# A change to a kernel

A Trainium2 kernel in raw Bass. Each change is traced through the code before it is run; then its result is given, and at the end why.

## The inputs

From the reference program:

~~~python
kernel_name = 'mk_sandwich_d1_jaxref_r8_afa092'
_drawn_inputs = setup_inputs
def setup_inputs(seed: int=0):
    np.random.seed(seed)
    _w = jnp.asarray
    def _L0_attn_setup():
        import jax, jax.numpy as jnp
        import numpy as np
        B, S, E, H = (4, 512, 128, 16)
        D = E // H
        def _phi(x):
            return jax.nn.elu(x) + 1.0
        key = jax.random.key(seed)
        k1, k2, k3 = jax.random.split(key, 3)
        x = jax.random.normal(k1, (B, S, E), dtype=jnp.float32)
        W_qkv = jax.random.normal(k2, (E, 3 * E), dtype=jnp.float32) * E ** (-0.5)
        b_qkv = jnp.zeros((3 * E,), dtype=jnp.float32)
        W_proj = jax.random.normal(k3, (E, E), dtype=jnp.float32) * E ** (-0.5)
        b_proj = jnp.zeros((E,), dtype=jnp.float32)
        return {'x': x, 'W_qkv': W_qkv, 'b_qkv': b_qkv, 'W_proj': W_proj, 'b_proj': b_proj}
    _L0_attn_in = _L0_attn_setup()
    def _L0_ffn_setup():
        import jax, jax.numpy as jnp
        import numpy as np
        EPS = 1e-05
        LN_EPS = 1e-05
        NUM_EXPERTS = 8
        TOP_K = 2
        HIDDEN = 128
        INTER = 256
        def _swiglu(x, wg, wu, wd):
            return jax.nn.silu(x @ wg) * (x @ wu) @ wd
        key = jax.random.key(seed)
        ks = jax.random.split(key, 10)
        B, S, H, I, E = (8, 512, HIDDEN, INTER, NUM_EXPERTS)
        std_h = 1.0 / np.sqrt(H)
        std_i = 1.0 / np.sqrt(I)
        return {'x': jax.random.normal(ks[0], (B, S, H), dtype=jnp.float32), 'ln_scale': jnp.ones((H,), dtype=jnp.float32), 'ln_bias': jnp.zeros((H,), dtype=jnp.float32), 'gate_w': jax.random.normal(ks[1], (E, H), dtype=jnp.float32) * 0.01, 'Wg': jax.random.normal(ks[2], (E, H, I), dtype=jnp.float32) * std_h, 'Wu': jax.random.normal(ks[3], (E, H, I), dtype=jnp.float32) * std_h, 'Wd': jax.random.normal(ks[4], (E, I, H), dtype=jnp.float32) * std_i, 'sWg': jax.random.normal(ks[5], (H, I), dtype=jnp.float32) * std_h, 'sWu': jax.random.normal(ks[6], (H, I), dtype=jnp.float32) * std_h, 'sWd': jax.random.normal(ks[7], (I, H), dtype=jnp.float32) * std_i}
    _L0_ffn_in = _L0_ffn_setup()
    _d = {'L0_attn_x': _L0_attn_in['x'], 'L0_attn_W_qkv': _L0_attn_in['W_qkv'], 'L0_attn_b_qkv': _L0_attn_in['b_qkv'], 'L0_attn_W_proj': _L0_attn_in['W_proj'], 'L0_attn_b_proj': _L0_attn_in['b_proj'], 'L0_ffn_ln_scale': _L0_ffn_in['ln_scale'], 'L0_ffn_ln_bias': _L0_ffn_in['ln_bias'], 'L0_ffn_gate_w': _L0_ffn_in['gate_w'], 'L0_ffn_Wg': _L0_ffn_in['Wg'], 'L0_ffn_Wu': _L0_ffn_in['Wu'], 'L0_ffn_Wd': _L0_ffn_in['Wd'], 'L0_ffn_sWg': _L0_ffn_in['sWg'], 'L0_ffn_sWu': _L0_ffn_in['sWu'], 'L0_ffn_sWd': _L0_ffn_in['sWd']}
    _x0 = _d['L0_attn_x']
    _d['L0_attn_x'] = jax.random.normal(jax.random.fold_in(jax.random.key(seed), 1), (8, 1024, 128), dtype=_x0.dtype)
    del _x0
    return _d
def setup_inputs(seed=0):
    import zlib
    import numpy as np
    out = dict(_drawn_inputs(seed))
    spreads = {'L0_attn_b_qkv': (0.0, 0.1),
     'L0_attn_b_proj': (0.0, 0.1),
     'L0_ffn_ln_scale': (1.0, 0.2),
     'L0_ffn_ln_bias': (0.0, 0.1)}
    factors = {}
    for name, (base, spread) in spreads.items():
        noise = np.random.default_rng([zlib.crc32(name.encode()), seed]).standard_normal(out[name].shape)
        drawn = base * np.exp(spread * noise) if base else spread * noise
        out[name] = jnp.asarray(drawn.astype(out[name].dtype))
    for name, factor in factors.items():
        out[name] = (out[name] * factor).astype(out[name].dtype)
    return out
~~~

## The kernel

This version passes the check below. Parts that the changes do not touch are left out, as marked.

~~~python
import concourse.bass as bass
from concourse import mybir
from contextlib import ExitStack
import itertools
import math
P = 128
E = 128
B, S = 8, 1024
NT = S // P
HEADS, D = 16, 8
INTER = 256
IC = INTER // P
NE = 8
TOK = B * S
W = 2 * P
CAP = TOK + W
ROW = E + 16
QU = 8
HALF = QU // 2
YB = 4
MIX = 4
LISTS = 6
N1 = LISTS * QU
N2 = 24
TABLE = N1 + N2
UNITS = TABLE - 1
# ... lines 27 to 30 left out
TILES = 2
WSLOTS = 4
RING = 4
X_AHEAD = 3
DOWN_AFTER = 2
SLOTS_C = 4
# ... lines 37 to 40 left out
PER_STEP = len(ORDER)
PLAIN_STEP = B + 1
PLAIN = (PLAIN_STEP - MIX) * PER_STEP
# ... lines 44 to 51 stand in the diff
L_X1_OF_SLOT = {7: range(0, 2), 8: range(2, 4), 9: range(4, 6), 10: range(6, 7), 11: range(7, 8)}
FIRST = 5
FIRST_DONE = N1 + NE
SECOND_DONE = 64
LN_EPS = 1e-5
# ... lines 57 to 83 left out
L_U_OF_SLOT = 4
XN_OF_SLOT = {3: range(0, 1), 4: range(1, 3), 5: range(3, 4), 6: range(4, 6), 7: range(6, 7), 8: range(7, 8)}
FIRST_XNORM = 4
# ... lines 87 to 97 stand in the diff
L_RANK_SLOT = 7
W_WEIGHTS_AT = (0, 1, 2, 3, 4)
L_WEIGHTS_AT = (68, 69, 70, 71, 81)
# ... lines 101 to 123 left out
def program(nc, x, w_qkv, b_qkv, w_proj, b_proj, ln_scale, ln_bias, gate_w, wg, wu, wd, swg, swu, swd, out):
# ... lines 125 to 131 left out
    routed_dram = nc.dram_tensor("routed_dram", (2 * TOK + PADS, E), f32, kind="Internal").ap()
    routed_v = routed_dram[0:2 * TOK, :].rearrange("(b p t) f -> b p (t f)", b=B, p=P)
    ctx = ExitStack()
    with ctx:
        def sb(name, shape, dt=f32):
            return ctx.enter_context(nc.sbuf_tensor(name, shape, dt))
        def pb(name):
            return ctx.enter_context(nc.psum_tensor(name, [P, 512], f32))
        def sem(name):
            return ctx.enter_context(nc.semaphore(name))
# ... lines 142 to 147 left out
        ident = sb("ident", [P, P])
# ... lines 149 to 177 left out
        xn = sb("xn", [P, NT, ROW])
# ... lines 179 to 184 left out
        v1 = sb("v1", [P, NT, ROW])
# ... lines 186 to 192 left out
        st_r = [sb(f"st_r{i}", [P, 2 * NT, 6]) for i in range(2)]
        sum_a, gap_a, mean_a = (sb(f"{i}_a", [P, NT]) for i in ("sum", "gap", "mean"))
        sum_r, gap_r, mean_r, var_r = (sb(f"{i}_r", [P, 2 * NT]) for i in ("sum", "gap", "mean", "var"))
        ve_a, nt_a, r_a = (sb(f"{i}_a", [P, NT]) for i in ("ve", "nt", "r"))
# ... lines 197 to 199 left out
        ve = sb("ve", [P, 2 * NT])
        nt_ = sb("nt_", [P, 2 * NT])
# ... lines 202 to 237 left out
        done = sb("done", [P, NE])
# ... lines 239 to 259 left out
        before_i = sb("before_i", [P, GROUPS], i32)
        unit_pack = sb("unit_pack", [P, GROUPS], i32)
        unit_ef = sb("unit_ef", [P, TABLE])
# ... lines 263 to 271 stand in the diff
        bank_h = [pb("bank_h0"), pb("bank_h1")]
        ring = [bank_g[0], bank_h[0], bank_g[1], bank_h[1]]
        gate_banks, up_banks = [bank_g[0], bank_p[0]], [bank_h[0], bank_p[1]]
        row_banks, y_banks = [bank_g[1], bank_t[0]], [bank_h[1], bank_t[1]]
        alone_row_banks, alone_y_banks = [bank_g[1], bank_p[0]], [bank_h[1], bank_p[1]]
# ... lines 277 to 281 left out
        w_in = [sem(f"w_in{i}") for i in range(WSLOTS)]
# ... lines 283 to 290 left out
        xnT_sb, q_exp, kv_exp, uT_sb, r_done = sem("xnT_sb"), sem("q_exp"), sem("kv_exp"), sem("uT_sb"), sem("r_done")
        xbT_sb = sem("xbT_sb")
        ssilu, sy_sb = sem("ssilu"), sem("sy_sb")
# ... lines 294 to 300 stand in the diff
        dve = sem("dve")
        sp_passed = sem("sp_passed")
        dve_passed, pool_passed = sem("dve_passed"), sem("pool_passed")
# ... lines 304 to 308 left out
        pads_ready, table_ready = sem("pads_ready"), sem("table_ready")
        res_ready = sem("res_ready")
        lane_out = [sem("lane_out0"), sem("lane_out1"), sem("lane_out2"), sem("lane_out3")]
        pads_in = sem("pads_in")
        xb_in = [sem(f"xb_in{i}") for i in range(QU)]
        y_out = [[sem(f"y_out{i}_{t}") for t in range(TILES)] for i in range(YB)]
# ... lines 315 to 321 stand in the diff
        def is_int(b):
            return isinstance(b, int)
        def w_unit(i):
            return wgu[0][:, i % WSLOTS, :]
        def pair(b):
            places = [work[:, 1 + 2 * i:3 + 2 * i, :].rearrange("p a n -> p (a n)") for i in range(2)]
            places += [pad_rows[:, :, :].rearrange("p e n -> p (e n)")[:, 0:2 * NT * E], u_rows_[:, :, :, :].rearrange("p a t n -> p (a t n)")[:, 0:2 * NT * E]]
            return places[b % SLOTS_C].rearrange("p (t c n) -> p t c n", c=2, n=E)
        def kept(b, a, z):
            return keep[:, ds(b, 1), a:z].rearrange("p b n -> p (b n)")
        def u_bank(i):
            return bank_t[1 - i]
# ... lines 334 to 345 left out
        def sy_bank(m, half):
            return alone_y_banks[half] if m == B - 1 else y_banks[0]
        def kv_bank(f, i):
            return (bank_g[0], bank_h[0], bank_p[0], bank_p[1])[i] if f >= MIX else bank_p[i % 2]
        def down_block(i):
            if i < IC:
                return swdn[:, i * E:(i + 1) * E]
            return wdn[:, (i - IC) // IC, (i - IC) % IC * E:((i - IC) % IC + 1) * E]
        scaled = wgu[1][:, :, :].rearrange("p e n -> p (e n)").rearrange("p (c n) -> p c n", n=E)
        def sum_banks(b):
            return ((bank_g[1], bank_t[0]), (bank_g[0], bank_p[0]), (bank_h[0], bank_p[1]))[b - SUMMED]
        def order(j):
            return ORDER if j + MIX < B else L_ORDER
        def slot_of(n):
            if n >= PLAIN_UNIT:
                return PLAIN + n - PLAIN_UNIT
            j, i = divmod(n, QU)
            return j * PER_STEP + [at for at, what in enumerate(order(j)) if what == "e"][i]
        def slots_of(step):
            j, shared, unit = step - MIX, 0, (step - MIX) * QU
            for i, what in enumerate(order(j) if step < PLAIN_STEP else ("e",) * QU):
# ... lines 367 to 370 left out
                else:
                    yield k, None, (shared // 2, shared % 2)
                    shared += 1
        def own_ring(m):
            return 0 <= m < MIX - 1
        def has(b):
            return 0 <= b < B
        block = ctx.enter_context(nc.Block())
        @block.sync
        def _(sp):
            def load_x(b):
                if b >= 2:
                    sp.wait_ge(x_loaded[b % 2], 16 * (b // 2))
                sp.dma_start(kept(b, 0, NT * E), x_v[b, :, :]).then_inc(x_loaded[b % 2], 16)
# ... lines 385 to 412 left out
            for b in range(4, B):
                if b == 4:
                    sp.wait_ge(spare_in, 16)
                if b == B - 2:
                    sp.wait_ge(w_out, 32)
                load_x(b)
            def load_weights(n):
                e = sp.value_load(unit_ei[0:1, n:n + 1], min_val=0, max_val=NE - 1)
                sp.dma_start(w_unit(n), wgu_dram[ds(e, 1), :, :].rearrange("e p n -> p (e n)")).then_inc(w_in[n % WSLOTS], 16)
            def load_unit(n):
                i = n % QU
                row = sp.value_load(unit_row[0:1, n:n + 1], min_val=0, max_val=SLOTS - W)
                sp.dma_start(xb[i // HALF][:, TILES * (i % HALF):TILES * (i % HALF) + TILES, :],
                             slots_dram[ds(row, W), :].rearrange("(p t) n -> p t n", t=TILES)).then_inc(xb_in[i], 16)
            def load_pads(experts):
                sp.wait_ge(pads_ready, 1)
                for e in experts:
                    row = sp.value_load(pad_i[0:1, e:e + 1], min_val=0, max_val=NE * CAP - W)
                    sp.dma_start(slots_dram[ds(row, W), :].rearrange("(p t) n -> p (t n)", t=TILES),
# ... lines 432 to 443 stand in the diff
            def store_last():
                mid = NT // 2 * E
                for i, (a, z) in enumerate(((0, mid), (mid, 2 * mid))):
                    sp.wait_ge(res_ready, B + i)
                    sp.dma_start(out_v[B - 1, :, a:z], kept(B - 1, a, z)).then_inc(stored, 16)
            def rows_landed(batches):
                for lane in lane_out:
                    sp.wait_ge(lane, 16 * (2 * NT // LANES) * batches)
            def y_landed(units):
                for place in range(YB):
                    for done in y_out[place]:
                        sp.wait_ge(done, 16 * len([n for n in range(units) if n // HALF % YB == place]))
            sp.wait_ge(table_ready, 1)
            sp.wait_ge(w_out, 32)
            for n in range(WSLOTS):
                load_weights(n)
# ... lines 460 to 472 stand in the diff
                for half in range(2):
                    if j < LISTS and i == (ROWS_AT if j < LISTS - 1 else LAST_ROWS_AT)[half]:
                        sp.wait_ge(table_ready, j + 2)
                        sp.wait_ge(yi_sb, 2 * j + half + 1)
                        if j == LISTS - 1:
                            sp.wait_ge(pads_in, 16 * NE)
                        rows_landed(min(j + 3, B))
                        for at in range(half * HALF, half * HALF + HALF):
                            load_unit((j + 1) * QU + at)
                if N1 <= n < UNITS - QU:
# ... lines 483 to 485 left out
                if n == C_LOAD_AT[0]:
                    y_landed(FIRST_DONE)
                if n in C_LOAD_AT:
                    load_pair(C_LOAD_AT.index(n))
            y_landed(SECOND_DONE)
            for b in range(SUMMED, B - 1):
# ... lines 492 to 497 left out
            sp.wait_ge(stored, 16 * (B + 1))
        @block.gpsimd
        def _(pool):
            g = nc.gpsimd
            n = [0]
            def link(ins):
                n[0] += 1
                ins.then_inc(setup, 1)
# ... lines 506 to 543 left out
            def scatter(k, i):
# ... lines 545 to 547 left out
                at = k * 2 * NT + i
                if at >= LANES:
                    pool.wait_ge(lane_out[i % LANES], 16 * (at // LANES))
                g.indirect_dma_start(slots_dram, bass.IndirectOffsetOnAxis(ap=slot_i[k % 2][:, c * NT + t:c * NT + t + 1], axis=0),
                                     u_row[k % 2][:, t, :], None).then_inc(lane_out[i % LANES], 16)
            def scatter_y(n):
# ... lines 554 to 556 left out
                for t in range(TILES):
                    pool.wait_ge(y_sb, TILES * n + t + 1)
                    at = TILES * k + t
                    g.indirect_dma_start(routed_dram, bass.IndirectOffsetOnAxis(ap=yi[:, h % (2 * YB), at:at + 1], axis=0), yb[h % YB][:, at, :], None).then_inc(y_out[h % YB][t], 16)
# ... lines 561 to 575 left out
        def _(pe):
            mm = nc.tensor.matmul
            pe.wait_ge(consts, 1)
            def gate_sums():
                pe.wait_ge(setup_ps, 1)
                mm(bank_h[0][:, 0:NE], ones[:, :], gate_s[:, :], start=True, stop=True)
                mm(bank_h[0][:, NE:2 * NE], ln_bi_w[:, :], gate_t[:, :], start=True, stop=True).then_inc(setup_ps, 1)
            def attn(k, uses):
                pe.wait_ge(kvm_sb, of(k, 1, 1))
                pe.wait_ge(pq_sb, of(k, 2, 2))
                for i in uses:
# ... lines 587 to 593 left out
                    sums = bank_p[i % 2][:, :].rearrange("p (h n) -> p h n", h=2)[:, :, E:E + HEADS]
                    mm(sums, ones_bf[:, 0:P], eps_z[:, :, :], start=False, stop=True).then_inc(attn_ps, 1)
            def transpose_xn(f, halves=range(2)):
                pe.wait_ge(xn_act, of(f, 1, 1))
                for i in halves:
# ... lines 599 to 610 left out
                    for t in range(4 * i, 4 * i + 4):
                        last = nc.tensor.transpose(bank_t[i][:, (t % 4) * P:(t % 4 + 1) * P], xn[:, t, 0:E], ident[:, :])
# ... lines 613 to 625 left out
            def keys_values(f, uses):
                for i in uses:
# ... lines 628 to 637 left out
                    for h in range(2):
# ... lines 639 to 641 left out
                        last = mm(o, xnT[:, t * P:(t + 1) * P], wqkv[:, E:3 * E], start=False, stop=True)
                    last.then_inc(kv_ps, 1)
            def sums(f):
                for t in range(NT):
                    if t % 2 == 0:
                        pe.wait_ge(pk_sb, of(f, 4, t // 2 + 1))
                    last = mm(bank_t[0][:, 0:E + 1], pk[:, t, :], v1[:, t, 0:E + 1], start=t == 0, stop=t == NT - 1)
# ... lines 649 to 697 left out
            def ranks(m):
# ... lines 699 to 703 left out
                for t in range(1, NT + 1):
                    last = mm(o[:, t * NE:(NT + 1) * NE], ones_bf[:, 0:P], oh[:, 0:(NT + 1 - t) * NE], start=False, stop=t == NT)
# ... lines 706 to 733 left out
            def group_experts():
                at = {i: 3 * (i if i >= 0 else QU + 2 + i) for i in range(-2, QU)}
                number = pe.snap(pack_reg, min_val=0, max_val=(1 << 3 * (QU + 2)) - 1)
                return {i: ((number >> at[i]) & (NE - 1)).with_bounds(min_val=0, max_val=NE - 1) for i in at}
            def transpose_x(n):
# ... lines 739 to 741 left out
                for t in range(TILES):
                    last = nc.tensor.transpose(row_bank(n)[:, t * P:(t + 1) * P], xb[n % QU // HALF][:, TILES * (n % HALF) + t, 0:E], ident[:, :])
                last.then_inc(xbT_ps, 1)
            def gate_up(k, n):
                pe.wait_ge(w_in[n % WSLOTS], 16 * (n // WSLOTS) + 16)
                pe.wait_ge(xbT_sb, n + 1)
                f = MIX + k // PER_STEP
                for bank, which, ready, read in ((gate_bank(k), 0, gate_ps, silu), (up_bank(k), 1, up_ps, hid_sb)):
# ... lines 750 to 753 left out
                    for c in range(IC):
                        last = mm(bank[:, c * W:(c + 1) * W], w_unit(n)[:, which * INTER + c * P:which * INTER + (c + 1) * P], xbT[:, n % RING, :], start=True, stop=True)
                    last.then_inc(ready, 1)
            def shared_gate_up(k, m, half, c):
                pe.wait_ge(uT_sb, 2 * m + half + 1)
                for bank, which, ready, read in ((gate_bank(k), 0, gate_ps, silu), (up_bank(k), 1, up_ps, hid_sb)):
                    pe.wait_ge(read, k)
                    mm(bank[:, :], swgu[:, which * INTER + c * P:which * INTER + (c + 1) * P], uT[:, half * 512:(half + 1) * 512], start=True, stop=True).then_inc(ready, 1)
            read_of = {}
            def y_bank_read(bank, done, count):
                if bank.name in read_of:
                    pe.wait_ge(*read_of[bank.name])
                read_of[bank.name] = done, count
            def down(n, e):
# ... lines 768 to 770 left out
                for t in range(TILES):
                    for c in range(IC):
                        last = mm(y_bank(n)[:, t * E:(t + 1) * E], hid[:, k % RING, c * W + t * P:c * W + (t + 1) * P],
                                  wdn[:, ds(e, 1), c * E:(c + 1) * E].rearrange("p e n -> p (e n)"), start=c == 0, stop=c == IC - 1)
                last.then_inc(y_ps, 1)
            def shared_down(k, m, half):
                pe.wait_ge(hid_sb, k + 1)
                y_bank_read(sy_bank(m, half), sy_sb, 2 * m + half + 1)
                for t in range(4):
                    for c in range(IC):
                        last = mm(sy_bank(m, half)[:, t * E:(t + 1) * E], hid[:, (k - 1 + c) % RING, t * P:(t + 1) * P], swdn[:, c * E:(c + 1) * E], start=c == 0, stop=c == IC - 1)
                last.then_inc(sy_ps, 1)
            def mixed(s):
                m, first = s - 1, (s - MIX) * QU
# ... lines 785 to 788 left out
                if not has(s):
                    pe.wait_ge(att_sb, 4 * B)
# ... lines 791 to 799 left out
                def down_of(i):
                    k_, n_, piece_ = slots[i]
# ... lines 802 to 855 left out
            pe.wait_ge(att_sb, 4 * B)
            pe.wait_ge(uT_sb, 2 * B)
            pe.wait_ge(rank_read, B)
            load_pack(LISTS - 1)
# ... lines 860 to 865 left out
            for n in range(PLAIN_UNIT, N1):
                plain(LISTS - 1, n, e)
            load_pack(LISTS)
            for i in range(X_AHEAD):
                transpose_x(N1 + i)
            for n in range(N1, UNITS):
                if n % QU == 0:
                    e = group_experts()
                plain(n // QU, n, e)
                if n % QU == PACK_AT and n // QU + 1 < GROUPS:
                    load_pack(n // QU + 1)
# ... lines 877 to 892 stand in the diff
        @block.scalar
        def _(act):
            A = nc.scalar.activation
            def xnT_of(f, halves=range(2)):
                for i in halves:
                    act.wait_ge(xnT_ps, of(f, 2, i + 1))
                    A(xnT[:, i * 512:(i + 1) * 512], bank_t[i][:, :], ACT.Copy).then_inc(xnT_sb, 1)
            def exps_q(f):
                for i in range(2):
                    act.wait_ge(q_ps, of(f, 2, i + 1))
                    A(q_e[:, i, :], bank_p[i][:, :], ACT.Exp, bias=minus1[:, 0:1]).then_inc(q_exp, 1)
            def exps_kv(f, uses):
                for i in uses:
# ... lines 906 to 909 left out
                    A(v1[:, 2 * i:2 * i + 2, 0:E], o[:, :, E:2 * E], ACT.Copy)
                    A(k_e[:, i % 2, :, :], o[:, :, 0:E], ACT.Exp, bias=minus1[:, 0:1]).then_inc(kv_exp, 1)
            def silu_of(k):
                act.wait_ge(gate_ps, k + 1)
                A(act_g[k % (RING if k >= PLAIN else 2)], gate_bank(k)[:, :], ACT.Silu).then_inc(silu, 1)
            def u_of(k, par):
                act.wait_ge(norm_done, of(k, 1, 3))
                for t in range(NT // 2, NT):
                    ins = A(u_row[par][:, t, 0:E], kept(k, t * E, (t + 1) * E), ACT.Identity, bias=nb_r[par][:, t:t + 1], scale=r_r[par][:, NT + t:NT + t + 1])
                ins.then_inc(u_act, 1)
            def xn_of(f, par, tiles):
                act.wait_ge(norm_done, of(f, 1, 1))
                for t in tiles:
                    ins = A(xn[:, t, 0:E], kept(f, t * E, (t + 1) * E), ACT.Identity, bias=nb_r[par][:, NT + t:NT + t + 1], scale=r_r[par][:, 2 * NT + t:2 * NT + t + 1])
                if t == (NT - 1 if f else NT // 2 - 1):
                    ins.then_inc(xn_act, 1)
            def x1_of(k, tiles):
                act.wait_ge(u_dve, k + 1)
                for t in tiles:
                    x1 = kept(k, t * E, (t + 1) * E)
                    ins = A(x1, x1, ACT.Identity, bias=kept(k, 2 * NT * E + t, 2 * NT * E + t + 1))
                if t == NT - 1:
                    ins.then_inc(x1_shifted, 1)
            def centring():
                for part in range(1 + NE):
# ... lines 935 to 937 left out
                    for i in blocks:
                        ins = A(scaled[:, i, :], down_block(i), ACT.Copy, scale=-1.0 / E, accum_out=means[:, i:i + 1])
                    ins.then_inc(mean_taken, 1)
                    yield
                    act.wait_ge(mean_taken, part + 1)
                    for i in blocks:
                        ins = A(down_block(i), down_block(i), ACT.Identity, bias=means[:, i:i + 1])
                    ins.then_inc(centred, 1)
                    yield
            centre = centring()
            def router_exp(m):
                act.wait_ge(r_ready, of(m, 1, 1))
                A(r_exp[:, :, :], r_in[:, :, :], ACT.Exp).then_inc(r_done, 1)
            def uT_of(k, i):
# ... lines 952 to 954 left out
                A(uT[:, i * 512:(i + 1) * 512], u_bank(i)[:, :], ACT.Copy).then_inc(uT_sb, 1)
# ... lines 956 to 979 left out
            def shared(m, par, stage):
                half = 1 if stage in (3, 5, 6) else 0
                k = par * 2 + half
                if stage in (0, 2, 3, 5):
                    c = 1 if stage in (2, 5) else 0
                    act.wait_ge(sgate_ps, of(m, 4, 2 * half + c + 1))
                    if m or half:
                        act.wait_ge(shid_sb, of(m, 4, 2 * half + c - 1))
                    A(act_s[:, c, :], ring[(k + 2 * c) % 4][:, :], ACT.Silu).then_inc(ssilu, 1)
                if stage in (4, 6):
                    act.wait_ge(sy_ps, of(m, 2, half + 1))
                    A(kept(m, (NT + 4 * half) * E, (NT + 4 * half + 4) * E), ring[k % 4][:, :], ACT.Copy).then_inc(sy_sb, 1)
# ... lines 992 to 995 left out
            for rows in (spare_rows, pad_rows[:, :, :]):
                A(rows.rearrange("p e n -> p (e n)"), minus1[:, 0:1].to_broadcast([P, n_zero]), ACT.Copy, scale=0.0).then_inc(zero_rows, 1)
# ... lines 998 to 1001 left out
            def x_of(n):
                act.wait_ge(xbT_ps, n + 1)
                A(xbT[:, n % RING, :], row_bank(n)[:, 0:W], ACT.Copy).then_inc(xbT_sb, 1)
            def y_of(n):
                h, k = n // HALF, n % HALF
                act.wait_ge(y_ps, n + 1)
                if k == 0 and h >= YB:
                    for done in y_out[h % YB]:
                        act.wait_ge(done, 16 * HALF * (h // YB))
                for t in range(TILES):
                    at = TILES * k + t
                    A(yb[h % YB][:, at, :], y_bank(n)[:, t * E:(t + 1) * E], ACT.Copy, scale=yw[:, h % (2 * YB), at:at + 1]).then_inc(y_sb, 1)
            def sy_of(m, half):
                act.wait_ge(sy_ps, 2 * m + half + 1)
                A(kept(m, (NT + 4 * half) * E, (NT + 4 * half + 4) * E), sy_bank(m, half)[:, :], ACT.Copy).then_inc(sy_sb, 1)
            def mixed(s):
                m, first = s - 1, (s - MIX) * QU
# ... lines 1019 to 1032 left out
                def down_read(i):
                    _, n_, piece_ = slots[i]
# ... lines 1035 to 1038 left out
                for i, (k, n, piece) in enumerate(slots):
# ... lines 1040 to 1046 left out
                    if n is not None and n + MIX_AHEAD < first + QU:
# ... lines 1048 to 1056 left out
                        down_read(i - DOWN_AFTER)
                    if has(s + 1) and i in XN_OF_SLOT:
                        xn_of(s + 1, (s + 1) % 2, XN_OF_SLOT[i])
# ... lines 1060 to 1091 stand in the diff
                y_of(PLAIN_UNIT - DOWN_AFTER + i)
            for i in range(X_AHEAD):
                x_of(PLAIN_UNIT + i)
            for n in range(PLAIN_UNIT, N1):
                plain(n, N1)
            for i in range(X_AHEAD):
# ... lines 1098 to 1120 stand in the diff
            v = nc.vector
            base, n = [0], [0]
            def inc(ins):
                n[0] += 1
                ins.then_inc(dve, 1)
                return n[0]
            def wait(k=None):
                dv.wait_ge(dve, base[0] + (n[0] if k is None else k))
            def link(ins):
                inc(ins)
                wait()
            def rsqrt(dst, var, t):
                k = inc(v.tensor_scalar(dst.bitcast(i32), var.bitcast(i32), -0.5, float(0x5f3759df), ALU.mult, ALU.add))
                yield
                wait(k)
                k = inc(v.tensor_tensor(t, dst, dst, ALU.mult))
                yield
                wait(k)
                k = inc(v.tensor_tensor(t, t, var, ALU.mult))
                yield
                wait(k)
                k = inc(v.scalar_tensor_tensor(out=t, in0=t, scalar=-10.0 / 3.0, in1=t, op0=ALU.add, op1=ALU.mult))
                yield
                wait(k)
                k = inc(v.scalar_tensor_tensor(out=dst, in0=t, scalar=5.0, in1=dst, op0=ALU.add, op1=ALU.mult))
                yield
                wait(k)
                k = inc(v.tensor_tensor(t, dst, dst, ALU.mult))
                yield
                wait(k)
                k = inc(v.scalar_tensor_tensor(out=t, in0=t, scalar=-0.5 * THIRD ** 3, in1=var, op0=ALU.mult, op1=ALU.mult))
                yield
                wait(k)
                k = inc(v.scalar_tensor_tensor(out=dst, in0=t, scalar=1.5 * THIRD, in1=dst, op0=ALU.add, op1=ALU.mult))
                yield
                wait(k)
# ... lines 1157 to 1185 left out
            def weights_setup():
# ... lines 1187 to 1206 left out
                v.scalar_tensor_tensor(out=gate_c[:, :], in0=bank_h[0][:, 0:NE], scalar=-1.0 / E, in1=gate_s[:, :], op0=ALU.mult, op1=ALU.add).then_inc(setup_ps, 1)
                yield
            def phi(f):
# ... lines 1210 to 1223 left out
                v.tensor_scalar(kvm[:, E:E + HEADS], head_mask[:, :], bank_t[0][:, E:E + 1], None, ALU.mult).then_inc(kvm_sb, 1)
# ... lines 1225 to 1229 left out
            def products(m, par):
                for half in range(2):
                    for c in range(2):
                        count = of(m, 4, 2 * half + c + 1)
                        dv.wait_ge(ssilu, count)
                        dv.wait_ge(sup_ps, count)
                        if m:
                            dv.wait_ge(sy_ps, of(m, 2, half - 1))
                        v.tensor_tensor(hid_s[:, half, c, :], act_s[:, c, :], ring[(par * 2 + half + 2 * c + 1) % 4][:, :], ALU.mult).then_inc(shid_sb, 1)
                        yield
            def attention(f):
                for i in range(4):
# ... lines 1242 to 1246 left out
                    for h in range(2):
                        last = v.tensor_tensor(att[:, 2 * i + h, :].rearrange("p (h m) -> p h m", m=D), a[:, h, 0:E].rearrange("p (h m) -> p h m", m=D),
                                               zr[:, i % 2, h, :].unsqueeze(2).to_broadcast([P, HEADS, D]), ALU.mult)
                    last.then_inc(att_sb, 1)
                    yield
                dv.wait_ge(att_sb, of(f, 4, 4))
            def residual(k, par):
                x1 = kept(k, 0, NT * E).rearrange("p (t n) -> p t n", n=E)
                for t in range(NT):
                    last = v.scalar_tensor_tensor(out=x1[:, t, :], in0=att[:, t, :], scalar=r_a[:, t:t + 1], in1=kept(k, t * E, (t + 1) * E), op0=ALU.mult, op1=ALU.add)
# ... lines 1257 to 1269 left out
            def norms(k, g, par):
# ... lines 1271 to 1277 left out
                at = slice(a if k is not None else NT + a, NT + z)
# ... lines 1279 to 1410 left out
            def nothing():
                return iter(())
# ... lines 1413 to 1439 left out
            def chosen(n, units):
# ... lines 1441 to 1446 left out
                count = min(units, N2)
# ... lines 1448 to 1461 left out
            def table(j):
# ... lines 1463 to 1490 left out
                at = slice(j * QU, (j + 1) * QU)
# ... lines 1492 to 1590 left out
            for t in range(NT // 2, NT):
                last = v.tensor_scalar(xn[:, t, 0:E], kept(0, t * E, (t + 1) * E), r_r[0][:, 2 * NT + t:2 * NT + t + 1], nb_r[0][:, NT + t:NT + t + 1], ALU.mult, ALU.add)
            last.then_inc(xn_dve, 1)
# ... lines 1594 to 1598 left out
            def tails(h):
                j, half, place = h // 2, h % 2, h % (2 * YB)
                x_ = xb[half]
                for k in range(half * HALF, (half + 1) * HALF):
                    if j * QU + k < UNITS:
# ... lines 1604 to 1607 left out
                own = unit_ef[:, h * HALF:(h + 1) * HALF].unsqueeze(2).to_broadcast([P, HALF, TILES])
                c = inc(v.tensor_tensor(other[:, place, :].rearrange("p (u t) -> p u t", t=TILES), x_[:, :, E + 1].rearrange("p (u t) -> p u t", t=TILES), own, ALU.not_equal))
                yield
                wait(c)
                c = inc(v.tensor_tensor(yw[:, place, :], other[:, place, :], x_[:, :, E + 3], ALU.mult))
                yield
                wait(c)
                inc(v.tensor_tensor(yi[:, place, :], other[:, place, :], x_[:, :, E], ALU.add))
                c = inc(v.tensor_tensor(yw[:, place, :], yw[:, place, :], x_[:, :, E + 2], ALU.add))
# ... lines 1617 to 1620 left out
            def unit(n):
                if n % HALF == 0:
# ... lines 1623 to 1662 stand in the diff
                for t in tiles:
                    x1 = kept(b, t * E, (t + 1) * E)
                    ins = v.scalar_tensor_tensor(out=x1, in0=y_of(t), scalar=r[:, t:t + 1], in1=x1, op0=ALU.mult, op1=ALU.add)
                    if t < tiles[-1]:
                        if t % 2:
# ... lines 1668 to 1711 stand in the diff
            for n_ in range(PLAIN_UNIT, N1):
                unit(n_)
                for _ in range(P_STRAND):
                    next(final, None)
            assert not any(True for _ in final)
            rest = last_stage()
# ... lines 1718 to 1724 stand in the diff
                pass
_INS = ['L0_attn_x', 'L0_attn_W_qkv', 'L0_attn_b_qkv', 'L0_attn_W_proj', 'L0_attn_b_proj', 'L0_ffn_ln_scale',
        'L0_ffn_ln_bias', 'L0_ffn_gate_w', 'L0_ffn_Wg', 'L0_ffn_Wu', 'L0_ffn_Wd', 'L0_ffn_sWg', 'L0_ffn_sWu', 'L0_ffn_sWd']
def kernel(**inputs):
    import numpy as _np
    import concourse.bacc as _bacc
    from concourse import mybir as _mybir
    from concourse.bass_utils import run_bass_kernel_spmd as _run
    nc = _bacc.Bacc("TRN2", target_bir_lowering=False, num_devices=1)
    arrays, args = {}, []
    for name in _INS:
        a = _np.ascontiguousarray(inputs[name])
        arrays[f"in_{name}"] = a
        args.append(nc.dram_tensor(f"in_{name}", a.shape, _mybir.dt.from_np(a.dtype), kind="ExternalInput").ap())
    args.append(nc.dram_tensor("out_dram", (B, S, E), _mybir.dt.float32, kind="ExternalOutput").ap())
# ... lines 1740 to 1742 left out
~~~

## The check

Each version is built for the chip and then run in the instruction-level simulator with its race detector on. The run must end, and the outputs must be finite and agree with the reference within bounds. A version can fail by a data race, a semaphore race, a deadlock, NaN or inf, wrong values, a read of memory that it has not written, or a refusal by the build. The simulator fills memory that was never written with NaN and refuses most reads of bytes that still belong to an earlier tile. The race detector takes semaphore waits and drains, with what follows from them, as order. Queue order serves between TensorE's matmuls and transposes, except in the row-tile case below; on another engine it does not order a compute instruction's write after an earlier compute instruction's read, whatever the distance. It also counts as data races, when nothing orders them, two engines on one PSUM bank and 32-partition quadrant, reads included; two matmuls from different row tiles of one tiling mode into one bank and quadrant; and two Pool instructions in which different Q7 cores both read or both write the same 16 partitions, the cores being counted from each operand's start partition. A wait on an engine's compute instruction covers its earlier compute instructions. Most reads of SBUF or PSUM bytes last written under another tensor's name are refused, padding included.

## Change 1, to the kernel above

~~~diff
--- before.py
+++ after.py
@@ -44,8 +44,9 @@
 PLAIN_UNIT = (PLAIN_STEP - MIX) * QU
 ALONE_UNIT = (B - MIX) * QU
 C_GROUPS = ((0, 1), (1, 2), (3, 2))
+NORMED = 4
 C_OUT_AT = 3
-STORES = (0, 1, 2, 5, 3, 6, 4)
+STORES = (4, 0, 1, 2, 5, 3, 6)
 X1_TILES = {2: range(0, 2), 3: range(2, 5), 4: range(5, 6), 5: range(6, 8)}
 X1_OF_SLOT = {5: range(0, 2), 6: range(2, 3), 7: range(3, 4), 8: range(4, 5), 9: range(5, 6), 10: range(6, 7), 11: range(7, 8)}
 CENTRE_AT = (0, 1, 2, 3, 4, 5)
@@ -87,11 +88,13 @@
 STAGES = 7
 ROWS_AT = (4, 5)
 LAST_ROWS_AT = (3, 5)
-C_LOAD_AT = (60, 61, 62, 63, 64)
-C_FROM = 61
-C_STRAND = 3
-C_NORM_FROM = {0: 67}
-C_NORM_STEP = 2
+C_LOAD_AT = (58, 60, 62, 64, 66)
+C_FROM = 60
+C_STRAND = (3, 4)
+C_STRAND_FROM = 64
+SQUARES_FROM = 61
+SQUARES_STEP = 5
+QUARTERS = 4
 SUMMED = B - 3
 PADS_AT = (40, 41, 42, 43)
 L_EXP_SLOT = 5
@@ -263,9 +266,8 @@
         unit_w = sb("unit_w", [P, TABLE], i32)
         pad_f = sb("pad_f", [P, NE])
         pad_i = sb("pad_i", [P, NE], i32)
-        sq, r_t = sb("sq", [P, B - SUMMED, NT]), sb("r_t", [P, B - SUMMED, NT])
-        st_c = sb("st_c", [P, 2 * NT, 6])
-        r_c = sb("r_c", [P, 2, 2 * NT])
+        sq, r_t = sb("sq", [P, B, NT]), sb("r_t", [P, B - SUMMED, NT])
+        r_c = sb("r_c", [P, len(C_GROUPS), 2 * NT])
         bank_t = [pb("bank_t0"), pb("bank_t1")]
         bank_p = [pb("bank_p0"), pb("bank_p1")]
         bank_g = [pb("bank_g0"), pb("bank_g1")]
@@ -294,7 +296,7 @@
         silu, y_sb = sem("silu"), sem("y_sb")
         mean_taken, centred = sem("mean_taken"), sem("centred")
         x1_shifted, y_normed, rc_ready = sem("x1_shifted"), sem("y_normed"), sem("rc_ready")
-        tail_ps, sq_done = sem("tail_ps"), sem("sq_done")
+        sq_ready, tail_ps, sq_done = sem("sq_ready"), sem("tail_ps"), sem("sq_done")
         norm_done = sem("norm_done")
         u_dve, u_act, xn_act = sem("u_dve"), sem("u_act"), sem("xn_act")
         logit_read, rank_read = sem("logit_read"), sem("rank_read")
@@ -315,7 +317,7 @@
         stored = sem("stored")
         minus_set = sem("minus_set")
         pair_in = [sem(f"pair_in{i}") for i in range(SLOTS_C)]
-        pair_in_2 = sem("pair_in_2")
+        last_in = [sem(f"last_in{i}") for i in range(QUARTERS)]
         pair_sum, pair_read = sem("pair_sum"), sem("pair_read")
         def of(b, n, k=0):
             return b * n + k
@@ -432,12 +434,14 @@
                                  pad_rows[:, TILES * e:TILES * e + TILES, :].rearrange("p t n -> p (t n)")).then_inc(pads_in, 16)
             def load_pair(b):
                 if b >= SLOTS_C:
-                    sp.wait_ge(pair_read, b - SLOTS_C + 1)
+                    sp.wait_ge(pair_read, 2 * (b - SLOTS_C + 1))
                 sp.dma_start(pair(b).rearrange("p t c n -> p (t c n)"), routed_v[b, :, :]).then_inc(pair_in[b % SLOTS_C], 16)
             def load_last_pair():
-                sp.wait_ge(pair_read, B - SLOTS_C)
-                for done, at in ((pair_in[(B - 1) % SLOTS_C], slice(0, NT * E)), (pair_in_2, slice(NT * E, 2 * NT * E))):
-                    sp.dma_start(pair(B - 1).rearrange("p t c n -> p (t c n)")[:, at], routed_v[B - 1, :, at]).then_inc(done, 16)
+                sp.wait_ge(pair_read, 2 * (B - SLOTS_C))
+                width = 2 * NT * E // QUARTERS
+                for q in range(QUARTERS):
+                    at = slice(q * width, (q + 1) * width)
+                    sp.dma_start(pair(B - 1).rearrange("p t c n -> p (t c n)")[:, at], routed_v[B - 1, :, at]).then_inc(last_in[q], 16)
             def store(b, i):
                 sp.wait_ge(res_ready, i + 1)
                 sp.dma_start(out_v[b, :, :], kept(b, 0, NT * E)).then_inc(stored, 16)
@@ -460,13 +464,12 @@
             rows_landed(2)
             for n in range(QU):
                 load_unit(n)
-            for n in range(UNITS):
+            for n in range(UNITS - WSLOTS):
                 j, i = divmod(n, QU)
                 sp.wait_ge(up_ps, slot_of(n) + 1)
-                if n + WSLOTS < UNITS:
-                    if i == QU - WSLOTS and j < LISTS:
-                        sp.wait_ge(table_ready, j + 2)
-                    load_weights(n + WSLOTS)
+                if i == QU - WSLOTS and j < LISTS:
+                    sp.wait_ge(table_ready, j + 2)
+                load_weights(n + WSLOTS)
                 if n in PADS_AT:
                     share = NE // len(PADS_AT)
                     load_pads(range(PADS_AT.index(n) * share, PADS_AT.index(n) * share + share))
@@ -877,16 +880,25 @@
             for n in range(UNITS - DOWN_AFTER, UNITS):
                 down(n, e[n % QU])
             def sum_routed(b):
+                parts = QUARTERS if b == B - 1 else 2
+                n_t = NT // parts
+                def place(q):
+                    h, at = q * n_t // 4, q * n_t % 4
+                    return sum_banks(b)[h][:, at * E:(at + n_t) * E]
+                def shared_in(q):
+                    mm(place(q), ident[:, :], kept(b, (NT + q * n_t) * E, (NT + (q + 1) * n_t) * E), start=True, stop=False)
                 for h in range(2):
-                    mm(sum_banks(b)[h][:, :], ident[:, :], kept(b, (NT + 4 * h) * E, (NT + 4 * h + 4) * E), start=True, stop=False)
-                for h in range(2):
-                    if b == B - 1 and h:
-                        pe.wait_ge(pair_in_2, 16)
+                    shared_in(h * parts // 2)
+                for q in range(parts):
+                    if b == B - 1:
+                        pe.wait_ge(last_in[q], 16)
                     else:
                         pe.wait_ge(pair_in[b % SLOTS_C], 16 * (b // SLOTS_C + 1))
                     for c in range(2):
-                        last = mm(sum_banks(b)[h][:, :].rearrange("p (t n) -> p t n", n=E), ident[:, :], pair(b)[:, 4 * h:4 * h + 4, c, :], start=False, stop=c == 1)
+                        last = mm(place(q).rearrange("p (t n) -> p t n", n=E), ident[:, :], pair(b)[:, q * n_t:(q + 1) * n_t, c, :], start=False, stop=c == 1)
                     last.then_inc(tail_ps, 1)
+                    if q % (parts // 2) + 1 < parts // 2:
+                        shared_in(q + 1)
             pe.wait_ge(sy_sb, 2 * B)
             for b in range(SUMMED, B):
                 sum_routed(b)
@@ -1060,32 +1072,45 @@
                     x1_tiles = X1_OF_SLOT if has(s) else L_X1_OF_SLOT
                     if i in x1_tiles:
                         x1_of(m, x1_tiles[i])
-            def c_norm(g):
-                first, batches = C_GROUPS[g]
+            def c_norm(b):
+                g = [b >= first for first, _ in C_GROUPS].count(True) - 1
                 act.wait_ge(rc_ready, g + 1)
-                for b in range(first, first + batches):
+                for t in range(NT):
+                    y = kept(b, (NT + t) * E, (NT + t + 1) * E)
+                    at = (b - C_GROUPS[g][0]) * NT + t
+                    ins = A(y, y, ACT.Copy, scale=r_c[:, g, at:at + 1])
+                ins.then_inc(y_normed, 1)
+            def early_squares():
+                for b in range(SUMMED):
+                    if b >= 2:
+                        act.wait_ge(sq_ready, b - 1)
+                    place = (v1, xn)[b % 2]
                     for t in range(NT):
-                        y = kept(b, (NT + t) * E, (NT + t + 1) * E)
-                        at = (b - first) * NT + t
-                        ins = A(y, y, ACT.Copy, scale=r_c[:, g % 2, at:at + 1])
+                        if t % 4 == 0:
+                            act.wait_ge(pair_read, 2 * b + t // 4 + 1)
+                        ins = A(place[:, t, 0:E], kept(b, (NT + t) * E, (NT + t + 1) * E), ACT.Square, accum_out=sq[:, b, t:t + 1])
                         if t == NT - 1:
-                            ins.then_inc(y_normed, 1)
+                            ins.then_inc(sq_ready, 1)
                         yield
             def squares(b):
                 i = b - SUMMED
                 place = hid_s[:, i, :, :] if i < 2 else act_s[:, :, :]
-                for h in range(2):
-                    act.wait_ge(tail_ps, 2 * i + h + 1)
-                    for t in range(4):
-                        ins = A(place[:, h, t * E:(t + 1) * E], sum_banks(b)[h][:, t * E:(t + 1) * E], ACT.Square, accum_out=sq[:, i, 4 * h + t:4 * h + t + 1])
-                ins.then_inc(sq_done, 1)
+                parts = QUARTERS if b == B - 1 else 2
+                n_t = NT // parts
+                for t in range(NT):
+                    if t % n_t == 0:
+                        act.wait_ge(tail_ps, 2 * i + t // n_t + 1)
+                    h, at = t // 4, t % 4 * E
+                    ins = A(place[:, h, at:at + E], sum_banks(b)[h][:, at:at + E], ACT.Square, accum_out=sq[:, b, t:t + 1])
+                    if t == NT - 1 or b == B - 1 and t == NT // 2 - 1:
+                        ins.then_inc(sq_done, 1)
             def plain(n, z):
                 if n + X_AHEAD < z:
                     x_of(n + X_AHEAD)
                 silu_of(slot_of(n))
                 if n >= N1 or n - DOWN_AFTER >= PLAIN_UNIT:
                     y_of(n - DOWN_AFTER)
-            early_norm = {g: c_norm(g) for g in C_NORM_FROM}
+            pieces = early_squares()
             for s in range(MIX, PLAIN_STEP):
                 mixed(s)
             for i in range(DOWN_AFTER):
@@ -1098,23 +1123,19 @@
                 x_of(N1 + i)
             for n in range(N1, UNITS):
                 plain(n, UNITS)
-                for g in early_norm:
-                    if n >= C_NORM_FROM[g]:
-                        for _ in range(C_NORM_STEP):
-                            next(early_norm[g], None)
+                if n >= SQUARES_FROM:
+                    for _ in range(SQUARES_STEP):
+                        next(pieces, None)
             for n in range(UNITS - DOWN_AFTER, UNITS):
                 y_of(n)
             act.wait_ge(hid_sb, PLAIN + UNITS - PLAIN_UNIT)
-            for g in range(2):
-                for _ in early_norm[g] if g in early_norm else c_norm(g):
-                    pass
+            for _ in pieces:
+                pass
+            for b in range(3):
+                c_norm(b)
             squares(SUMMED)
-            last_norm = c_norm(2)
-            for _ in range(NT):
-                next(last_norm)
+            c_norm(3)
             squares(SUMMED + 1)
-            for _ in last_norm:
-                pass
             squares(SUMMED + 2)
         @block.vector
         def _(dv):
@@ -1623,40 +1644,25 @@
                     for _ in tails(n // HALF):
                         pass
                 hidden(slot_of(n))
-            def c_sums(first, batches, st):
-                for b in range(first, first + batches):
-                    dv.wait_ge(pair_in[b % SLOTS_C], 16 * (b // SLOTS_C + 1))
-                    v.tensor_tensor(pair(b)[:, :, 0, :], pair(b)[:, :, 0, :], pair(b)[:, :, 1, :], ALU.add).then_inc(pair_sum, 1)
+            def c_adds(b):
+                routed, shared = pair(b), kept(b, NT * E, 2 * NT * E).rearrange("p (t n) -> p t n", n=E)
+                half = [slice(0, NT // 2), slice(NT // 2, NT)]
+                dv.wait_ge(pair_in[b % SLOTS_C], 16 * (b // SLOTS_C + 1))
+                for h in range(2):
+                    v.tensor_tensor(routed[:, half[h], 0, :], routed[:, half[h], 0, :], routed[:, half[h], 1, :], ALU.add).then_inc(pair_sum, 1)
                     yield
-                    dv.wait_ge(pair_sum, b + 1)
-                    shared = kept(b, NT * E, 2 * NT * E).rearrange("p (t n) -> p t n", n=E)
-                    v.tensor_tensor(shared, shared, pair(b)[:, :, 0, :], ALU.add).then_inc(pair_read, 1)
+                for h in range(2):
+                    dv.wait_ge(pair_sum, 2 * b + h + 1)
+                    v.tensor_tensor(shared[:, half[h], :], shared[:, half[h], :], routed[:, half[h], 0, :], ALU.add).then_inc(pair_read, 1)
                     yield
-                    dv.wait_ge(pair_read, b + 1)
-                    for t in range(NT):
-                        c_last[0] = inc(v.bn_stats(st[:, (b - first) * NT + t, :], kept(b, (NT + t) * E, (NT + t + 1) * E)))
-                        if t % 2:
-                            yield
-            def c_var(var, st):
-                z = NT * (st.shape[1] // NT)
-                sums, gap = sum_r[:, 0:z], gap_r[:, 0:z]
-                wait(c_last[0])
-                inc(v.scalar_tensor_tensor(out=sums, in0=st[:, :, 2], scalar=E * LN_EPS, in1=st[:, :, 5], op0=ALU.add, op1=ALU.add))
-                c = inc(v.tensor_tensor(gap, st[:, :, 1], st[:, :, 4], ALU.subtract))
-                yield
-                wait(c)
-                c = inc(v.scalar_tensor_tensor(out=gap, in0=gap, scalar=0.25, in1=gap, op0=ALU.mult, op1=ALU.mult))
-                yield
-                wait(c)
-                c = inc(v.scalar_tensor_tensor(out=var, in0=sums, scalar=1.0 / E, in1=gap, op0=ALU.mult, op1=ALU.add))
-                yield
-                wait(c)
+            def root(r, sums, var, t):
+                wait(inc(v.tensor_scalar(var, sums, 1.0 / E, LN_EPS, ALU.mult, ALU.add)))
+                yield from rsqrt(r, var, t)
             def c_scale(g):
-                n_t = C_GROUPS[g][1] * NT
-                yield from c_var(ve[:, 0:n_t], st_of[g % 2][:, 0:n_t, :])
-                if g >= 2:
-                    dv.wait_ge(y_normed, C_GROUPS[g - 1][0])
-                yield from rsqrt(r_c[:, g % 2, 0:n_t], ve[:, 0:n_t], nt_[:, 0:n_t])
+                first, batches = C_GROUPS[g]
+                n_t = batches * NT
+                dv.wait_ge(sq_ready, first + batches)
+                yield from root(r_c[:, g, 0:n_t], sq[:, first:first + batches, :].rearrange("p b t -> p (b t)"), ve[:, 0:n_t], nt_[:, 0:n_t])
                 dv.sem_inc(rc_ready, 1)
             def c_out(b, r, y_of, tiles=range(NT)):
                 dv.wait_ge(x1_shifted, b + 1)
@@ -1668,44 +1674,41 @@
                             yield
                 ins.then_inc(res_ready, 1)
                 yield
-            def c_group_out(g):
-                first, batches = C_GROUPS[g]
-                for b in range(first, first + batches):
-                    dv.wait_ge(y_normed, b + 1)
-                    dv.wait_ge(x1_shifted, b + 1)
-                    v.tensor_tensor(kept(b, 0, NT * E), kept(b, 0, NT * E), kept(b, NT * E, 2 * NT * E), ALU.add).then_inc(res_ready, 1)
-                    yield
+            def c_add_out(b):
+                dv.wait_ge(y_normed, b + 1)
+                dv.wait_ge(x1_shifted, b + 1)
+                v.tensor_tensor(kept(b, 0, NT * E), kept(b, 0, NT * E), kept(b, NT * E, 2 * NT * E), ALU.add).then_inc(res_ready, 1)
+                yield
             def summed(b):
                 return lambda t: sum_banks(b)[t // 4][:, t % 4 * E:(t % 4 + 1) * E]
-            st_of = [st_c, st_r[0]]
-            c_last = [0]
             def last_stage():
-                yield from c_sums(*C_GROUPS[0], st_of[0])
+                yield from c_adds(0)
+                yield from c_adds(1)
+                more = itertools.chain(c_adds(2), c_adds(3), c_adds(4))
                 for g in range(len(C_GROUPS)):
-                    sums = c_sums(*C_GROUPS[g + 1], st_of[(g + 1) % 2]) if g + 1 < len(C_GROUPS) else nothing()
                     for _ in c_scale(g):
-                        next(sums, None)
+                        next(more, None)
                         yield
-                    for _ in sums:
+                    if g == 0:
+                        for _ in more:
+                            yield
+                yield True
+                yield from c_out(NORMED, r_c[:, 2, NT:2 * NT], lambda t: kept(NORMED, (NT + t) * E, (NT + t + 1) * E))
+                for b in range(3):
+                    yield from c_add_out(b)
+                for i in range(2):
+                    b, r, var = SUMMED + i, r_t[:, i, :], ve[:, i * NT:i * NT + NT]
+                    dv.wait_ge(sq_done, i + 1)
+                    for at, _ in enumerate(root(r, sq[:, b, :], var, nt_[:, i * NT:i * NT + NT])):
+                        if at == C_OUT_AT and i:
+                            yield from c_add_out(3)
                         yield
-                yield True
-                outs = itertools.chain(c_group_out(0), c_group_out(1))
-                for _ in outs:
-                    yield
-                outs = c_group_out(2)
-                for i in range(3):
-                    r, var = r_t[:, i, :], ve[:, i % 2 * NT:i % 2 * NT + NT]
-                    dv.wait_ge(sq_done, i + 1)
-                    c = inc(v.tensor_scalar(var, sq[:, i, :], 1.0 / E, LN_EPS, ALU.mult, ALU.add))
-                    wait(c)
-                    for at, _ in enumerate(rsqrt(r, var, nt_[:, i % 2 * NT:i % 2 * NT + NT])):
-                        if at == C_OUT_AT and 0 < i:
-                            next(outs)
-                        yield
-                    if i < 2:
-                        yield from c_out(SUMMED + i, r, summed(SUMMED + i))
+                    yield from c_out(b, r, summed(b))
                 for h in range(2):
-                    yield from c_out(B - 1, r_t[:, B - 1 - SUMMED, :], summed(B - 1), range(h * NT // 2, (h + 1) * NT // 2))
+                    t = slice(h * NT // 2, (h + 1) * NT // 2)
+                    dv.wait_ge(sq_done, 2 + h + 1)
+                    yield from root(r_t[:, 2, t], sq[:, B - 1, t], ve[:, t], nt_[:, t])
+                    yield from c_out(B - 1, r_t[:, 2, :], summed(B - 1), range(t.start, t.stop))
             for s in range(MIX, PLAIN_STEP):
                 mixed(s, s % 2)
             final = last_table()
@@ -1718,7 +1721,7 @@
             held = False
             for n_ in range(N1, UNITS):
                 unit(n_)
-                for _ in range(C_STRAND):
+                for _ in range(C_STRAND[n_ >= C_STRAND_FROM]):
                     if n_ >= C_FROM and not held:
                         held = next(rest)
             for _ in rest:
~~~

### Trace

1. Hunks in order.
 - Constants: `NORMED = 4`; `STORES` becomes (4,0,1,2,5,3,6); `C_LOAD_AT` (58,60,62,64,66); `C_FROM` 60; `C_STRAND` (3,4); `SQUARES_*`; `QUARTERS`; the `C_NORM_*` names go.
 - Buffers: `sq` grows to [P,8,NT]; `st_c` goes; `r_c` becomes [P,3,16].
 - Semaphores: `sq_ready` added; `pair_in_2` replaced by `last_in[4]`.
 - SP: `load_pair` waits on `pair_read` 2*(b-3); the last pair is loaded in quarters; the weights loop is shortened.
 - PE: `sum_routed` works in quarters for batch 7.
 - ACT: `early_squares` writes `v1`/`xn`; `c_norm(b)` runs per batch; `squares` counts `sq_done` differently.
 - DVE: `c_adds`, `root`, `c_scale`, `c_add_out` and `last_stage` are rewritten.

2. SP loading. `pair(b)` uses place b%4: work, work, `pad_rows`, `u_rows_`. Loads 0..4 come at n=58,60,62,64,66. UNITS is 48+24-1=71, so the new loop is `range(67)`, n=0..66; n=66 is included, and `load_weights(n + WSLOTS)` reaches 70. The removed trips 67..70 held only the `up_ps` waits and any `C_LOAD_AT`, `PADS_AT` or row work. The omitted `if N1 <= n < UNITS - QU` body ends at n=62. Nothing is lost.

3. Is every routed row written before the loads? `y_landed(FIRST_DONE)` with FIRST_DONE=56 now runs at n=58, formerly at n=60. Unit 55's `scatter_y` follows `y_of(55)`, which ACT issues in `plain(57)`, and SP at n=58 has passed `up_ps` of unit 58. No dependence of units up to 57 on SP's later work: `load_weights(62)` was issued in the same trip before it, and x loads for group 7 (units 56..63) come from earlier trips. Units continue to 62 on weights already issued; the x load for unit 58+8=66 is in that trip's omitted branch, before this line. No circular wait. Whether 56 units cover batches 0..4 is unchanged: load 4 was formerly at n=64, still behind `y_landed(FIRST_DONE)`, not SECOND_DONE. So coverage is as before.

4. `load_pair(4)` at n=66 waits `pair_read` >= 2. `c_adds(0)` gives pair_read 1,2 on its two shared adds. Does DVE get there without SP's later work? SP at n=66 blocks until then; remaining weights `load_weights(70)` precede it in the same trip. DVE `rest` starts at n_=60; `c_adds(0)` waits `pair_in[0]` >= 16, load 0 issued at n=58. With strand 3 at 60, the four yields finish in trips 60 and 61. No hang. At `c_adds(1)`, load 1 comes at SP n=60, after `up_ps` of unit 60, by PE. DVE in trip 61 may wait for that; PE needs `hid_sb` only of earlier units, and `hidden(slot_of(61))` came before the strand. PE's unit-60 gate_up has therefore run. Good.

5. DVE order by counts, from `next` on last_stage. Yields: c_adds(0) 4, c_adds(1) 4, total 8. Trips at 3 per n: 60..63 take 12, 64 on take 4. Then c_scale(0): `dv.wait_ge(sq_ready, 1)` at the ninth next, in trip n_=62. `sq_ready` 1 comes from ACT `early_squares` batch 0 at t=7. ACT starts at n=61 with 5 pieces, and 5 more at n=62: t=0..4 at 61, t=5..7 at 62. So sq_ready 1 is in ACT's trip 62, after `silu_of(62)` and `y_of(60)`. DVE waits in trip 62, after `hidden(62)`. ACT's `silu_of(62)` needs PE gate 62, which needs hidden for earlier units, done; `y_of(60)` needs down(60), which needs `hid_sb` of 60, done. Its batch 0 and 1 squares wait `pair_read` 2 and, for t=0,1 of batch 1, 3; c_adds(1) is complete by DVE trip 62. No cycle. If `x_of(65)` in ACT's trip 62 needs PE `transpose_x(65)`, that comes from an x load SP issued for n=57; PE's plain(62) order is omitted, but DVE had done hidden(62).

6. Middle trips. c_scale(0): root does its `wait(inc(...))` before the first yield, then rsqrt has 7 yields. During each, `next(more)`: c_adds(2) 4 yields and 3 of c_adds(3). Nexts 9..15: 62 has nexts 7,8,9; 63 has 10,11,12; 64 has 13..16. `c_adds(2)` begins at next 9, waiting on `pair_in[2]`, load 2 at SP n=62: issued after `up_ps` unit 62, and after DVE hidden(62) only PE work is needed. SP n=62 also does `load_weights(66)` and perhaps a unit load, whose waits are omitted. `c_adds(3)` begins at the fifth, next 13, in trip 64; load 3 at SP n=64, after gate_up(64). Good. `c_adds(4)` begins later: after g=0, the remaining of c_adds(3) 1 yield and c_adds(4) 4. Nexts 16 is c_adds(3)'s last, in trip 64; next 17, trip 65, begins c_adds(4), waiting `pair_in[0]` >= 32, load 4 at SP n=66.

7. Question: is that a deadlock? DVE sits in trip 65, after hidden(65). SP at n=66 needs `up_ps` of unit 66, i.e. PE gate_up(66). PE waits there for `hid_sb` on the bank's earlier reader (alternate bank, so unit 64 if two banks), `xbT_sb` >= 67, and `w_in` for 66, issued at SP n=62. `gate_banks` has two banks in passing code; the wait lines 750 to 753 are omitted. The `read, k` pattern in `shared_gate_up` waits `pe.wait_ge(read, k)`; k there counts from 0, so it asks that piece k-1 be read, i.e. hid_sb >= slot(66) means piece 65 done: DVE has done hidden(65). So either form is met.

8. More of PE's path to gate_up(66): plain(65) includes down(63), needing `hid_sb` 63 and a y bank read by ACT; transpose_x(68) and, in plain(66), transpose_x(69) need row banks copied by ACT `x_of`, and xb rows. ACT in plain(65) or (66) does `x_of(68)`, `silu`, `y_of(63)`, then pieces. Do the pieces block? Pieces by ACT trip: 61: 0..4, 62: 5..9, 63: 10..14, 64: 15..19, 65: 20..24, 66: 25..29. Batch 2 is pieces 16..23, batch 3 24..31. Batch 2's t=0 waits pair_read 5, `sq_ready` 1; c_adds(2) is done in next 12, trip 63. Piece 24 is batch 3 t=0: pair_read 7, `sq_ready` 2; c_adds(3) finishes by next 16, trip 64. So ACT's trip 65 runs. In ACT trip 66, pieces 25..29 need pair_read 8, also next 16. No block before `up_ps` 66, which needs `xbT_sb` 67: x_of(66) in ACT trip 63. Up for unit 66 does not need silu(66). SP's own trips 63..65 wait only `up_ps` and `load_weights`, plus omitted lines which end at n<63. The wait is met.

9. After c_adds(4): nexts 17..20, trip 65 all four. Next 21, trip 66: c_scale(1) waits `sq_ready` >= 3, i.e. pieces 0..23, ACT trip 65. Met. Its 7 yields are 21..27; g=2 waits `sq_ready` 5: batch 3 and 4, piece 39, ACT trip 68 (35..39). Next 28 in trip 67 (nexts 25..28). DVE waits in trip 67 for ACT trip 68. ACT trip 68: before the pieces, x_of(71) is skipped, `silu_of(68)`, `y_of(66)`. silu(68) needs PE gate_up(68), which needs hid_sb up to 66: DVE did hidden(66) before trip 67. y_of(66) needs down(66), hid 66, done. Trip 68 pieces 35..39, batch 4 pieces 32..39 with pair_read 10 done. Meets. PE before gate_up(68): plain(67) with down(65); fine.

10. SUMMED is B-3=5, so `early_squares` covers 0..4, 40 pieces. rc_ready 3 follows with next 35; then `yield True` holds.

11. Buffers `v1` and `xn` as dump for squares: `place[:, t, 0:E]`, both [P,NT,ROW] in SBUF, dead after attention by the last batch; PE's reads of v1 in `sums` and of xn in `transpose_xn` precede at unit 61, with ACT having since waited on PE results such as `gate_ps`, later on the in-order PE. DVE's reads of them, if any, are earlier too and covered by `hid_sb`-derived chains. Same-place reuse: batch 2 over batch 0, `act.wait_ge(sq_ready, b - 1)` gives 1, covering batch 0. Batch 4 waits 3. Closed. Is xn or v1 aliased as another view, such as `u_rows_` or the `wgu` slots? Definitions omitted lie elsewhere; both are their own `sb`.

12. Shared rows read by ACT `Square` while DVE writes: halves each wait on `pair_read`. c_norm writes in place over y: its own squares' reads precede; `rc_ready` follows DVE's wait on `sq_ready`, which covers them. Batch 4 uses no c_norm: `c_out(NORMED, r_c[:, 2, NT:2*NT], ...)`; group 2 is first=3, so batch 4 is columns 8..15. Right. Scale for c_norm(3) is g=2, columns 0..7. For b=1: g=1, offset 0; b=2: offset 8. Right.

13. r_c within c_out: `rsqrt` ends with yield, then `wait(k)`, so it is complete before `sem_inc`. ve and nt_ are reused across groups; rsqrt's waits cover each op up to its last, and earlier ones. In `last_stage`, i=0 uses ve 0:8, i=1 8:16, then h=0 0:4, h=1 4:8: all preceded by `wait`. In rsqrt, does `wait(k)` hold with base changes? `base` is set to 0 and only read, in `wait`, in the printed lines; unchanged.

14. c_out order: y_normed waits b+1 for 0..2, then 4 for batch 3; ACT runs c_norm(0..2), squares(5), c_norm(3), squares(6). DVE for i=0 waits sq_done 1, i=1 waits sq_done 2, which comes after c_norm(3); no cycle. c_out(4) reads `kept(4)` shared half, written by DVE c_adds; ordered by DVE's wait on `sq_ready` 5, which waited for pair_read 10. x1 residue waits `x1_shifted` 5.

15. res_ready order: 4,0,1,2, then i=0 gives 5, i=1 gives 3 mid-root then 6, then two for batch 7. STORES matches; `store_last` waits B+0=8 and 9: seven before, so 8 is the first half. Matches.

16. In c_out an inner step: `x1 = r*y + x1` per tile, in place, distinct tiles. In c_add_out i=1, `C_OUT_AT` 3 is within 0..6. Good.

17. PE sum_routed, b=7: parts 4, n_t 2; places are (bank 0, 0 and 256), (bank 1, 0 and 256). start=True on h=0 → shared_in(0), on h → shared_in(2). Then q=0 accumulates and stops; `0%2+1<2` gives shared_in(1) with start=True in the same bank, after group 0 closed. The Trainium skill says start clears bits of the whole bank, not data, so quarter 0 survives. q=1: `2<2` false; q=2: shared_in(3). All four filled. parts 2: `0+1<1` false. place widths: n_t*E=512 or 256. Good.

18. Bank conflict: the tail_ps increment for q=0 of batch 7 releases ACT's `squares(7)` tile reads of bank_h[0] at `tail_ps` >= 2*2+0+1=5, while PE goes on with shared_in(1) and q=1 into the same bank_h[0], same quadrants. Does anything order them? ACT waits only 5 for t=0,1; PE's shared_in(1) follows immediately, without a wait on `sq_done`. ACT reads `sum_banks(7)[0][:, 0:E]` at the same time as PE writes columns 256..511 of it. The Trainium skill states that two engines on one bank and quadrant collide even at disjoint columns, reads included. Nothing closes it.

19. Could PE be finished by chance? q=1 waits `last_in[1]`, a separate DMA, and even shared_in(1) is issued right after the increment, with no order relative to ACT's read. Later too: t=2,3 wait tail_ps 6, then bank_p[1] with q=2 read at 7 against q=3 writes. The same fault again.

20. Other new items. `load_last_pair` quarters are 512 columns, i.e. two tiles times two, matching `pair(b)[:, q*2:q*2+2]`. Its wait `pair_read` 8 frees place 3 after batch 3. Batches 5 and 6 load at places 1 and 2 through omitted lines; whether those waits suffice is not printed.

21. Forecast: semaphore counts and buffers close; the unguarded one is PE's quarter writes against ACT's `Square` reads in one bank, present on every schedule since no wait separates them. A data race on PSUM is expected first.

Verdict before the run: it fails with a data race (chance of passing: 6 in 100).

### Result

The version failed with a data race.

~~~text
PsumBankConflict: PSUM bank conflict (core 0): Activation READ(bank_h0) and the earlier PE WRITE(bank_h0) both use PSUM bank 6, partitions 0-31, and nothing orders them: the earlier instruction is PE instruction #1539 and engine Activation is only synchronized with PE instructions through #1536.
Prior Instruction I-7215 :  PE Matmult out=[dt.float32@bank_h0_set+256:[[512, 128], [1, 256]]] in=[dt.float32@u_rows_set+640:[[2304, 128], [256, 2], [1, 128]], dt.float32@ident_set:[[128, 128], [1, 128]]] start_tensor_calc=False stop_tensor_calc=True tile_size=(128, 128) tile_position=(0, 0)  update:S[tail_ps]++1
Current Instruction I-8483 : ACT Activation wait:S[tail_ps]>=5 out=[dt.float32@act_s_set:[[1024, 128], [1, 128]], dt.float32@sq_set+56:[[64, 128], [1, 1]]] in=[dt.float32@bank_h0_set:[[512, 128], [1, 128]], 0, 1, 0] func=ActivationFunctionType.Square 
~~~

## Trying a fix

Steps 18 and 19 found it. PE #1539 is quarter 1's closing matmult into bank_h0+256; ACT's Square of tile 0 waits only for tail_ps>=5, covering PE through #1536. ACT must wait for both quarters of a bank, in bank_p[1] too; the edit supplies 6 and 8.

~~~diff
--- before.py
+++ after.py
@@ -1097,8 +1097,7 @@
                 place = hid_s[:, i, :, :] if i < 2 else act_s[:, :, :]
                 parts = QUARTERS if b == B - 1 else 2
-                n_t = NT // parts
                 for t in range(NT):
-                    if t % n_t == 0:
-                        act.wait_ge(tail_ps, 2 * i + t // n_t + 1)
+                    if t % 4 == 0:
+                        act.wait_ge(tail_ps, 2 * i + (t // 4 + 1) * parts // 2)
                     h, at = t // 4, t % 4 * E
                     ins = A(place[:, h, at:at + E], sum_banks(b)[h][:, at:at + E], ACT.Square, accum_out=sq[:, b, t:t + 1])
~~~

Batches 5 and 6 keep the waits 1 to 4; batch 7 waits for 6 before bank_h[0] and 8 before bank_p[1], exactly PE's last write to each. PE's total is 8, so no wait is unreachable. The quartered loads, sums and split sq_done remain. DVE reads bank_h[0] only after sq_done 3, hence after both quarters. The remaining risk is a fault in omitted lines that this late conflict hid. Chance of passing: 90 in 100.

The patched version passed the check.

The run confirms that waiting for the whole bank removes the conflict, at `bank_p[1]` as well; it was not a run on a chip. The patch cures the fault. It gives up `Square` on batch 7's first quarter in each bank before the second is summed; quartered loads and the halves of `sq_done` stay. PE could instead wait, before `shared_in(q + 1)`, for ACT's reads of the released quarter, given a count for them.

## Why change 1 failed

The rule that decides the case, in the check's text and on the Trainium skill's PSUM page, is per bank and 32-partition quadrant, reads included, so disjoint columns do not help. Before change 1 each half had its own bank and raised `tail_ps` after its last write. The fault can also show on a chip: that page reports an error status and wrong data for colliding accesses.

The trace in hindsight. The forecast before the first run was right; step 18 decided it. Step 19's second site, `bank_p[1]` with quarters 2 and 3, is the same fault; no message names it, and the patched version closes it with the wait for 8.

False counts, harmless to the verdict:
- Step 6, "rsqrt has 7 yields": the code prints 8, so `c_scale(0)` takes nexts 9..16 and all of `c_adds(3)` falls inside it.
- Step 9, "Next 28 in trip 67": `c_scale(1)` takes 21..28, so the wait is in next 29, trip 68.
- Step 10, "next 35": 37.
- Step 16, "within 0..6": 0..7.

Steps 3, 7, 11 and 20 rested partly on left-out lines.

To carry over. When a PSUM result is split into finer pieces that are released one at a time, check that no piece still to be written shares a bank and quadrant with one already released to another engine, unless the write waits for that engine's accesses; disjoint columns are not enough.
